# A change to a kernel

A Trainium2 kernel in Tile for eight cores. Each change is traced through the code before it is run; then its result is given, and at the end why.

## The inputs

From the reference program:

~~~python
kernel_name = 'mk_early_fusion_d1_tok_img256_r4_fdeaf4'
~~~

The reference program's inputs, by name, type and shape, before any split over the cores:

~~~text
x: bfloat16 [8, 64, 128, 64]
txt: bfloat16 [8, 32, 64]
L0_tok_W: bfloat16 [64, 1152]
L0_attn_w_qkv: bfloat16 [192, 64]
L0_attn_w_proj: bfloat16 [64, 64]
L0_attn_b_proj: bfloat16 [64]
L0_ffn_gate_w: bfloat16 [64, 8]
L0_ffn_gate_b: bfloat16 [8]
L0_ffn_W1: bfloat16 [8, 64, 128]
L0_ffn_b1: bfloat16 [8, 128]
L0_ffn_W2: bfloat16 [8, 128, 64]
L0_ffn_b2: bfloat16 [8, 64]
~~~

## The kernel

This version passes the check below. Lines that stand in the diff are not repeated here, as marked.

~~~python
import numpy as np
import concourse.bass as bass
import concourse.tile as tile
from concourse import mybir
F32 = mybir.dt.float32
F16 = mybir.dt.float16
BF16 = mybir.dt.bfloat16
I32 = mybir.dt.int32
ALU = mybir.AluOpType
ACTF = mybir.ActivationFunctionType
# ... lines 11 to 16 stand in the diff
def kernel(tc, ins, outs):
    nc = tc.nc
    x, txt = ins["x"], ins["txt"]
    out = outs[0]
    p = np.arange(16)[None, :]
    f = np.arange(9)[:, None]
    ang = 2 * np.pi * f * p / 16
    dft_np = np.concatenate([np.cos(ang) / 4, -np.sin(ang) / 4], 0).astype(np.float16)
# ... lines 25 to 30 stand in the diff
    c_const = nc.inline_tensor(const_np, name="c_const")
    with (
        tc.sbuf_pool(name="const", bufs=1) as cp,
        tc.sbuf_pool(name="work", bufs=2) as wk,
        tc.sbuf_pool(name="pp", bufs=4) as ppool,
        tc.psum_pool(name="ps", bufs=2) as ps,
        tc.psum_pool(name="pm", bufs=3) as pm,
        tc.psum_pool(name="po", bufs=1) as po,
        tc.manual_schedule(engines={ENG.PE, ENG.Activation, ENG.DVE, ENG.SP}),
    ):
        eps = cp.tile([128, 1], F32, name="eps")
        nc.vector.memset(eps[:], 1e-5)
        warm = cp.tile([128, 1], F32, name="warm")
        nc.scalar.activation(warm[:], eps[:], ACTF.Sqrt)
        dft = cp.tile([18, 16], F16, name="dft")
        nc.sync.dma_start(out=dft[:], in_=c_dft[:, :])
        wf = cp.tile([18, 64, 64], BF16, name="wf")
        nc.sync.dma_start(out=wf[:], in_=ins["L0_tok_W"][:, :].rearrange("d (r c) -> r d c", r=18))
# ... lines 49 to 55 stand in the diff
        nc.gpsimd.dma_start(out=wqkv[:], in_=ins["L0_attn_w_qkv"][:, :].rearrange("(s r) c -> r s c", s=3))
        tx = cp.tile([32, 64], BF16, name="tx")
        nc.gpsimd.dma_start(out=tx[:], in_=txt[0])
        xs = cp.tile([128, 17, 4, 64], BF16, name="xs")
        xv = x[0].rearrange("c (n h j) v -> h c n (j v)", n=16, h=2, j=4)
        xsf = xs[:].rearrange("p n j v -> p n (j v)")
# ... lines 62 to 78 stand in the diff
        nc.sync.dma_start(out=b2[:], in_=ins["L0_ffn_b2"][:, :])
        wqT = cp.tile([64, 4, 32], BF16, name="wqT")
        wkT = cp.tile([64, 4, 32], BF16, name="wkT")
        nc.vector.memset(wqT[:], 0.0)
        nc.vector.memset(wkT[:], 0.0)
        vbd = cp.tile([128, 4, 17], F16, name="vbd")
        nc.vector.memset(vbd[:], 0.0)
        kbd = cp.tile([128, 4, 32], BF16, name="kbd")
        nc.vector.memset(kbd[:], 0.0)
        qbd = cp.tile([128, 4, 32], BF16, name="qbd")
        nc.vector.memset(qbd[:], 0.0)
        nmx = cp.tile([128, 1056], BF16, name="nmx")
        nc.vector.memset(nmx[:], 0.0)
        kone = cp.tile([128, 1], F32, name="kone")
# ... lines 93 to 100 stand in the diff
            nc.gpsimd.memset(vbd[32 * h:32 * h + 32, h, 16:17], 1.0)
        wvT = cp.tile([64, 64], BF16, name="wvT")
# ... lines 103 to 114 stand in the diff
        h_sb = cp.tile([128, 9, 64], F32, name="h_sb")
        h1 = cp.tile([128, 9, 64], F32, name="h1")
        obs = {
            0: cp.tile([128, 5, 64], BF16, name="ob0"),
# ... lines 119 to 125 stand in the diff
            P = src.shape[0]
            st = wk.tile([128, 4, 6], F32, name="st" + tag, tag="st")
            mv = wk.tile([128, 4, 2], F32, name="mv" + tag, tag="mv", bufs=4)
            for i in range(n):
                nc.vector.bn_stats(st[:P, i, :], src[:, i, :])
            for i in range(n):
                nc.vector.bn_aggr(mv[:P, i, :], st[:P, i, :])
            return mv
        def rstd_act(mv, P, n, tag):
            v = wk.tile([128, 4], F32, name="v" + tag, tag="v")
            y = wk.tile([128, 4], F32, name="y" + tag, tag="y", bufs=4)
            nc.scalar.activation(v[:P, :n], mv[:P, :n, 1], ACTF.Sqrt, bias=eps[:P])
            nc.vector.reciprocal(y[:P, :n], v[:P, :n])
            return y
        def rstd_dve(mv, P, n, tag):
            v = wk.tile([128, 4], F32, name="v" + tag, tag="v")
            y = wk.tile([128, 4], F32, name="y" + tag, tag="y", bufs=4)
            t = wk.tile([128, 4], F32, name="t" + tag, tag="t")
            ti = wk.tile([128, 4], I32, name="ti" + tag, tag="ti")
            nc.vector.tensor_scalar(v[:P, :n], mv[:P, :n, 1], 1e-5, None, op0=ALU.add)
            nc.vector.tensor_scalar(ti[:P, :n], v[:P, :n].bitcast(I32), 1, None, op0=ALU.logical_shift_right)
            nc.vector.tensor_scalar(y[:P, :n].bitcast(I32), ti[:P, :n], -1.0, float(0x5F3759DF), op0=ALU.mult, op1=ALU.add)
            for _ in range(2):
                nc.vector.tensor_tensor(t[:P, :n], y[:P, :n], y[:P, :n], op=ALU.mult)
                nc.vector.scalar_tensor_tensor(t[:P, :n], t[:P, :n], -0.5, v[:P, :n], op0=ALU.mult, op1=ALU.mult)
                nc.vector.scalar_tensor_tensor(y[:P, :n], t[:P, :n], 1.5, y[:P, :n], op0=ALU.add, op1=ALU.mult)
            return y
        def apply(src, dst, mv, y, i0, n):
            P = src.shape[0]
            for i in range(n):
                d, sr = dst[:, i], src[:, i, :]
                if len(d.shape) == 3:
                    sr = sr.unsqueeze(1).to_broadcast([P, 2, 64])
                nc.vector.tensor_scalar(d, sr, mv[:P, i0 + i, 0:1], y[:P, i0 + i:i0 + i + 1], op0=ALU.subtract, op1=ALU.mult)
        def transposes(src, n, tag):
            P = src.shape[0]
            tp = misc([64, 512], F16, "tp" + tag)
# ... lines 163 to 183 stand in the diff
        nc.vector.tensor_scalar(wqT[:, :, 1:17], wt[:, 0, :].rearrange("p (h d) -> p h d", h=4), 0.25, None, op0=ALU.mult)
        nc.vector.tensor_copy(wkT[:, :, 1:17], wt[:, 1, :].rearrange("p (h d) -> p h d", h=4))
        wq2 = wqT[:].rearrange("p h d -> p (h d)")
        wk2 = wkT[:].rearrange("p h d -> p (h d)")
        gr = misc([64, 2, 64], F32, "gr")
        for i, w in enumerate((wqT, wkT)):
            wd = cp.tile([64, 64], BF16, name=f"wd{i}")
            nc.gpsimd.tensor_copy(wd[:].rearrange("p (h d) -> p h d", h=4), w[:, :, 1:17])
            nc.tensor.matmul(gr[:, i, :], lhsT=wd[:], rhs=wd[:], start=True, stop=True)
        nc.vector.tensor_copy(wvT[:], wt[:, 2, :])
        nc.vector.tensor_copy(h_sb[0:32, 8, :], tx[:])
# ... lines 195 to 211 stand in the diff
        rs = cp.tile([64, 1], F32, name="rs")
        nc.vector.tensor_reduce(rs[:], gk[:], axis=AX.X, op=ALU.add)
        hself = cp.tile([64, 4], F32, name="hself")
        nc.gpsimd.tensor_copy(hself[:], hsel)
# ... lines 216 to 239 stand in the diff
            kB = cp.tile([128, 1056], BF16, name="kB")
            hc = cp.tile([128, 2, 64], F32, name="hcB")
# ... lines 242 to 248 stand in the diff
                apply(hc[:], hb[:], mv, y, 0, 2)
                tp = transposes(hb[:], 2, f"B{c}")
                nc.vector.tensor_copy(hnB[:, 256 * c:256 * c + 256], tp[:, 0:256])
            nc.vector.tensor_copy(hnB[:, 1024:1056], hnT[:, 1024:1056])
            for lo in (0, 352, 704):
                qk = ps.tile([128, 2, 512], F32, tag="s", name=f"qkB{lo}")
                nc.tensor.matmul(qk[:, 0, 0:352], lhsT=wq2, rhs=hnB[:, lo:lo + 352], start=True, stop=True)
                nc.tensor.matmul(qk[:, 1, 0:352], lhsT=wk2, rhs=hnB[:, lo:lo + 352], start=True, stop=True)
                nc.vector.tensor_copy(qB[:, lo:lo + 352], qk[:, 0, 0:352])
                nc.vector.tensor_copy(kB[:, lo:lo + 352], qk[:, 1, 0:352])
            nm = cp.tile([128, 4, 32], BF16, name="nmB")
            nc.vector.memset(nm[:], 0.0)
            ma = cp.tile([128, 2], F32, name="maB")
            for t in range(9):
                P = 32 if t == 8 else 128
                for h in range(4):
                    r = slice(32 * h, 32 * h + 32)
                    lq = qB[r, 128 * t:128 * t + P]
                    s = ps.tile([128, 2, 512], F32, tag="s", name=f"sB{t}_{h}")
                    for j in range(2):
                        nc.tensor.matmul(s[0:P, j, :], lhsT=lq, rhs=kB[r, 512 * j:512 * j + 512], start=True, stop=True)
                    s2 = misc([128, 32], F32, f"sxB{t}_{h}")
                    nc.tensor.matmul(s2[0:P], lhsT=lq, rhs=kB[r, 1024:1056], start=True, stop=True)
                    nc.vector.tensor_reduce(ma[0:P, 0:1], s[0:P].rearrange("p a b -> p (a b)"), axis=AX.X, op=ALU.max)
                    nc.vector.tensor_reduce(ma[0:P, 1:2], s2[0:P], axis=AX.X, op=ALU.max)
                    nc.vector.tensor_tensor(ma[0:P, 0:1], ma[0:P, 0:1], ma[0:P, 1:2], op=ALU.max)
                    nc.vector.tensor_scalar(nm[0:P, h, 0:1], ma[0:P, 0:1], -1.0, None, op0=ALU.mult)
                nt = misc([128, 128], BF16, f"ntB{t}")
                nc.tensor.transpose(nt[:, 0:P], nm[0:P].rearrange("p h d -> p (h d)"), identb[0:P, 0:P])
# ... lines 278 to 296 stand in the diff
                nc.tensor.matmul(vp[:, t, :], lhsT=hnT[:, 256 * c + 128 * t:256 * c + 128 * t + 128], rhs=wvT[:], start=True, stop=True)
            nc.vector.tensor_copy(va[:, 2 * c:2 * c + 2, :, 0:16], vp[:].rearrange("p t (h d) -> p t h d", h=4))
        kbd2 = kbd[:].rearrange("p h d -> p (h d)")
        qbd2 = qbd[:].rearrange("p h d -> p (h d)")
        def front_text():
            qk_t = misc([128, 128], F32, "qk_t")
            tcols = hnT[:, 1024:1056]
            nc.tensor.matmul(qk_t[:, 0:32], lhsT=wq2, rhs=tcols, start=True, stop=True)
            nc.tensor.matmul(qk_t[:, 32:64], lhsT=wk2, rhs=tcols, start=True, stop=True)
            for h in range(4):
                r = slice(32 * h, 32 * h + 32)
                nc.tensor.matmul(qk_t[r, 64:80], lhsT=tcols, rhs=wvT[:, 16 * h:16 * h + 16], start=True, stop=True)
            for h in range(4):
                r = slice(32 * h, 32 * h + 32)
                nc.vector.tensor_tensor(qbd[r, h, :], qk_t[r, 0:32], nmx[r, 1024:1056], op=ALU.add)
                nc.vector.tensor_scalar(kbd[r, h, :], qk_t[r, 32:64], kone[r], None, op0=ALU.add)
                nc.vector.tensor_copy(vbd[r, h, 0:16], qk_t[r, 64:80])
            wp = misc([64, 64], BF16, "wp")
            nc.tensor.transpose(wp[:], wpn[:], identb[0:64, 0:64])
# ... lines 316 to 333 stand in the diff
        COL = {0: 0, 2: 512, 3: 768, 1: 1024}
        o_ps = {}
        started = set()
        def av(c, idx, lhsT, rhs):
            if c not in o_ps:
                o_ps[c] = po.tile([128, 4, 4, 17], F32, tag="o", name=f"o{c}")
            nc.tensor.matmul(o_ps[c][idx], lhsT=lhsT, rhs=rhs, start=c not in started, stop=False, skip_group_check=True)
            started.add(c)
        class Unit:
            def __init__(self, c, qt, nq, kts, hp):
                self.a = (c, qt, nq, kts, hp)
            def S(self):
# ... lines 346 to 355 stand in the diff
                nc.scalar.activation(self.p[:], self.s[:], ACTF.Exp)
            def AV(self):
                c, qt, nq, kts, hp = self.a
                w = 128 * nq
                for j in range(2):
                    h = 2 * hp + j
                    for ki, kt in enumerate(kts):
                        for t in range(nq):
                            av(c, np.s_[:, qt + t - T0[c], h, :], self.p[:, j, w * ki + 128 * t:w * ki + 128 * t + 128], va[:, kt, h, :])
        class TextKeys:
            def __init__(self, c):
                self.c = c
            def S(self):
                c = self.c
                w = 128 * NT[c]
                self.s = ps.tile([128, 512], F32, tag="s", name=f"sx{c}")
                nc.tensor.matmul(self.s[:, 0:w], lhsT=kbd2, rhs=q_sb[:, COL[c]:COL[c] + w], start=True, stop=True)
            def E(self):
                w = 128 * NT[self.c]
                self.p = ppool.tile([128, 512], BF16, tag="pt", name=f"px{self.c}")
                nc.scalar.activation(self.p[:, 0:w], self.s[:, 0:w], ACTF.Exp)
            def AV(self):
                for t in range(NT[self.c]):
                    av(self.c, np.s_[:, t, :, :], self.p[:, 128 * t:128 * t + 128], vbd[:])
        class TextQueries:
            def S(self):
                self.s = ps.tile([128, 8, 128], F32, tag="s", name="st")
                for kt in range(8):
                    nc.tensor.matmul(self.s[:, kt, :], lhsT=k_sb[:, 128 * kt:128 * kt + 128], rhs=qbd2, start=True, stop=True)
                self.s2 = misc([128, 128], F32, "stt")
                nc.tensor.matmul(self.s2[:], lhsT=kbd2, rhs=qbd2, start=True, stop=True)
            def E(self):
                self.p = ppool.tile([128, 8, 128], BF16, tag="pt", name="ptx")
                nc.scalar.activation(self.p[:], self.s[:], ACTF.Exp)
                self.p2 = ppool.tile([128, 128], BF16, tag="ptt", name="ptt", bufs=1)
                nc.scalar.activation(self.p2[:], self.s2[:], ACTF.Exp)
            def AV(self):
                for h in range(4):
# ... lines 394 to 400 stand in the diff
            rc = wk.tile([128, 16], F32, name=f"rc{c}", tag="rc")
            ov = o[0:P, 0:n].rearrange("p t h d -> p (t h) d")
            nc.vector.reciprocal(rc[0:P, 0:4 * n], ov[:, :, 16])
            on = wk.tile([128, 4, 64], F16, name=f"on{c}", tag="on")
# ... lines 405 to 435 stand in the diff
            z = wk.tile([128, 4, 8], F32, name=f"z{c}", tag="z")
# ... lines 437 to 443 stand in the diff
            nc.vector.tensor_scalar(dn[0:P, 0:n], th[0:P, 0:n], -1.0, 1.0, op0=ALU.mult, op1=ALU.add)
            nc.vector.reciprocal(dn[0:P, 0:n], dn[0:P, 0:n])
            nc.vector.scalar_tensor_tensor(th[0:P, 0:n], th[0:P, 0:n], 1.0, dn[0:P, 0:n], op0=ALU.add, op1=ALU.mult)
            sm = wk.tile([128, 4], F32, name=f"sm{c}", tag="sm")
            nc.vector.tensor_reduce(sm[0:P, 0:n], th[0:P, 0:n], axis=AX.X, op=ALU.add)
            nc.vector.reciprocal(sm[0:P, 0:n], sm[0:P, 0:n])
            nc.vector.tensor_tensor(th[0:P, 0:n], th[0:P, 0:n], mk[0:P, 0:n], op=ALU.mult)
# ... lines 451 to 467 stand in the diff
            def up(self):
                P, c0 = self.P, COL[self.c] + self.P * self.t
                self.s = ps.tile([128, 2, 4, 128], F32, tag="s", name="m" + self.n)
                for e in range(8):
                    j = e % 2
                    nc.tensor.matmul(self.s[:, j, e // 2, 0:P], lhsT=w1c[64 * j:64 * j + 64, e, :], rhs=x2T[64 * j:64 * j + 64, c0:c0 + P], start=True, stop=True)
            def gelu(self):
                P = self.P
                self.hid = wk.tile([128, 2, 4, 128], BF16, name="hid" + self.n, tag="hid", bufs=5)
                nc.scalar.activation(self.hid[:, :, :, 0:P], self.s[:, :, :, 0:P], ACTF.Gelu)
            def down(self):
                P = self.P
                self.y = misc([128, 8, 64], F32, "y" + self.n)
                for e in range(8):
                    nc.tensor.matmul(self.y[0:P, e, :], lhsT=self.hid[:, e % 2, e // 2, 0:P], rhs=w2[:, e, :], start=True, stop=True)
            def scale(self):
# ... lines 484 to 498 stand in the diff
            F = 320 if c == 0 else 64 * n
            every = cp.tile([128, 8, F], BF16, name=f"every{c}")
            with tc.collective(replica_groups=[list(range(8))], shared_outs=[every[:]], sems=1) as cc:
# ... lines 502 to 510 stand in the diff
        for kts in ((0, 1),):
            units += [Unit(0, 0, 2, kts, 0), Unit(0, 0, 2, kts, 1), Unit(0, 2, 2, kts, 0), Unit(0, 2, 2, kts, 1)]
        for kt in range(2, 8):
# ... lines 514 to 537 stand in the diff
        front_v(0)
# ... lines 539 to 599 stand in the diff
~~~

## The check

Each version is built for the chip and then run in the instruction-level simulator with its race detector on. The run must end, and the outputs must be finite and agree with the reference within bounds. A version can fail by a data race, a semaphore race, a deadlock, NaN or inf, wrong values, a read of memory that it has not written, or a refusal by the build. The simulator fills memory that was never written with NaN and refuses most reads of bytes that still belong to an earlier tile. Tile gives a tile its slot at its first write; tiles of one tag take their slots in the order in which the code first writes them, while other ready work may be reordered; a deadlock over slots is found when the kernel is built.

## Change 1, to the kernel above

~~~diff
--- before.py
+++ after.py
@@ -11,6 +11,7 @@
 AX = mybir.AxisListType
 ENG = mybir.EngineType
 SAFE = (74.0 / 64.0) ** 2
+SHIFT = 0.125
 def input_shard_spec():
     m = ("core_a", "core_b", "hbm")
     return {"x": (m, None, None, None), "txt": (m, None, None)}
@@ -25,6 +26,7 @@
     const_np = np.zeros((128, 324), np.float16)
     const_np[:, 0:128] = np.eye(128)
     const_np[0:64, 128:192] = const_np[0:64, 192:256] = np.eye(64) - 1.0 / 64
+    const_np[64, 128:256] = 1.0 / (64 * SHIFT)
     const_np[0:64, 256:320] = np.kron(np.eye(4), np.ones((16, 16)))
     const_np[0:64, 320:324] = np.kron(np.eye(4), np.ones((16, 1)))
     c_dft = nc.inline_tensor(dft_np, name="c_dft")
@@ -49,7 +51,7 @@
         cst = cp.tile([128, 324], F16, name="cst")
         nc.gpsimd.dma_start(out=cst[:], in_=c_const[:, :])
         ident = cst[:, 0:128]
-        cen = cst[0:64, 128:256]
+        cen = cst[0:65, 128:256]
         hmask = cst[0:64, 256:320]
         hsel = cst[0:64, 320:324]
         wqkv = cp.tile([64, 3, 64], BF16, name="wqkv")
@@ -62,17 +64,15 @@
         for lo, hi in ((0, 5), (5, 9), (9, 16)):
             for h in range(2):
                 nc.sync.dma_start(out=xsf[64 * h:64 * h + 64, lo:hi], in_=xv[h][:, lo:hi])
-        w1r = cp.tile([64, 1024], BF16, name="w1r")
-        b1r = cp.tile([1, 1024], BF16, name="b1r")
-        nc.sync.dma_start(out=w1r[:].rearrange("k (e m) -> k e m", e=8), in_=ins["L0_ffn_W1"][:, :, :].rearrange("e k m -> k e m"))
-        nc.sync.dma_start(out=b1r[:].rearrange("k (e m) -> k e m", e=8), in_=ins["L0_ffn_b1"][:, :].unsqueeze(0))
+        w1r = cp.tile([65, 1032], BF16, name="w1r")
+        nc.sync.dma_start(out=w1r[0:64, 0:1024].rearrange("k (e m) -> k e m", e=8), in_=ins["L0_ffn_W1"][:, :, :].rearrange("e k m -> k e m"))
+        nc.sync.dma_start(out=w1r[64:65, 0:1024].rearrange("k (e m) -> k e m", e=8), in_=ins["L0_ffn_b1"][:, :].unsqueeze(0))
+        nc.sync.dma_start(out=w1r[0:64, 1024:1032], in_=ins["L0_ffn_gate_w"][:, :])
+        nc.sync.dma_start(out=w1r[64:65, 1024:1032], in_=ins["L0_ffn_gate_b"][:].unsqueeze(0))
         wpn = cp.tile([64, 64], BF16, name="wpn")
         nc.sync.dma_start(out=wpn[:], in_=ins["L0_attn_w_proj"][:, :])
         wpa = cp.tile([65, 64], BF16, name="wpa")
         nc.sync.dma_start(out=wpa[64:65, :], in_=ins["L0_attn_b_proj"][:].unsqueeze(0))
-        gwa = cp.tile([65, 8], BF16, name="gwa")
-        nc.sync.dma_start(out=gwa[0:64, :], in_=ins["L0_ffn_gate_w"][:, :])
-        nc.sync.dma_start(out=gwa[64:65, :], in_=ins["L0_ffn_gate_b"][:].unsqueeze(0))
         w2 = cp.tile([128, 8, 64], BF16, name="w2")
         nc.sync.dma_start(out=w2[:], in_=ins["L0_ffn_W2"][:, :, :].rearrange("e k m -> k e m"))
         b2 = cp.tile([8, 64], BF16, name="b2")
@@ -93,8 +93,8 @@
         nc.vector.memset(kone[:], 0.0)
         for h in range(4):
             nc.vector.memset(kone[32 * h:32 * h + 1, :], 1.0)
-        on64 = cp.tile([1, 128], BF16, name="on64")
-        nc.gpsimd.memset(on64[:], 1.0 / 64)
+        qm = cp.tile([128, 4, 1024], BF16, name="qm")
+        nc.vector.memset(qm[:], 0.0)
         va = cp.tile([128, 8, 4, 17], F16, name="va")
         nc.gpsimd.memset(va[:, :, :, 16:17], 1.0)
         for h in range(4):
@@ -103,12 +103,10 @@
         for h in range(2):
             nc.gpsimd.tensor_copy(xs[64 * h:64 * h + 64, 16], xs[64:128, 15, 3:4, :].to_broadcast([64, 4, 64]))
         oT = cp.tile([65, 1056], F16, name="oT")
-        nc.gpsimd.memset(oT[64:65, :], 1.0)
-        x2g = cp.tile([65, 1056], F16, name="x2g")
-        nc.gpsimd.memset(x2g[64:65, :], 1.0)
         identb = cp.tile([128, 128], BF16, name="identb")
         x2T = cp.tile([128, 1056], F16, name="x2T")
         w1c = cp.tile([128, 8, 128], F16, name="w1c")
+        gwc = cp.tile([64, 8], F16, name="gwc")
         hnT = cp.tile([64, 1056], F16, name="hnT")
         q_sb = cp.tile([128, 1024], BF16, name="q_sb")
         k_sb = cp.tile([128, 1024], BF16, name="k_sb")
@@ -119,7 +117,6 @@
             2: cp.tile([128, 2, 64], BF16, name="ob2"),
             3: cp.tile([128, 2, 64], BF16, name="ob3"),
         }
-        nc.gpsimd.memset(obs[0][:, 4, :], 0.0)
         def misc(shape, dt, name):
             return pm.tile(shape, dt, tag="m", name=name)
         def stats(src, n, tag):
@@ -163,21 +160,23 @@
             for i in range(n):
                 nc.tensor.transpose(tp[:, i * P:(i + 1) * P], src[:, i, :], ident[0:P, 0:P])
             return tp
-        M = cp.tile([128, 2, 4, 64], F16, name="M")
-        mp = misc([128, 32, 16], F32, "mp")
-        for dd in range(32):
-            nc.tensor.matmul(mp[:, dd, :], lhsT=wf[:, 2 * dd:2 * dd + 2, :].rearrange("r a c -> r (a c)"), rhs=dft[:], start=True, stop=True)
-        mpv = mp[:].rearrange("p d (b h j) -> p h d b j", b=2, h=2, j=4)
-        Mv = M[:].rearrange("p b j (d t) -> p t h d b j" if False else "p b j (d t) -> p t d b j", t=2)
+        M = cp.tile([128, 2, 2, 2, 4, 16], F16, name="M")
+        for g in range(2):
+            mp = misc([128, 16, 16], F32, f"mp{g}")
+            for dd in range(16):
+                d = 32 * g + 2 * dd
+                nc.tensor.matmul(mp[:, dd, :], lhsT=wf[:, d:d + 2, :].rearrange("r a c -> r (a c)"), rhs=dft[:], start=True, stop=True)
+            mpv = mp[:].rearrange("p d (b h j) -> p h b j d", b=2, h=2, j=4)
+            for d2 in range(2):
+                for h in range(2):
+                    src = mpv[64 * d2:64 * d2 + 64, h]
+                    dst = M[64 * h:64 * h + 64, g, d2]
+                    if g == 0:
+                        nc.vector.tensor_copy(dst, src)
+                    else:
+                        nc.scalar.copy(dst, src)
+        Mv = M[:].rearrange("p g t b j d -> p b j g d t")
         nc.vector.tensor_copy(identb[:], ident)
-        for h in range(2):
-            for d2 in range(2):
-                src = mpv[64 * d2:64 * d2 + 64, h]
-                dst = Mv[64 * h:64 * h + 64, d2]
-                if d2 == 0:
-                    nc.vector.tensor_copy(dst, src)
-                else:
-                    nc.scalar.copy(dst, src)
         wt = misc([64, 4, 64], BF16, "wt")
         for s in range(3):
             nc.tensor.transpose(wt[:, s, :], wqkv[:, s, :], identb[0:64, 0:64])
@@ -195,17 +194,17 @@
         mvt = stats(h_sb[0:32, 8:9, :], 1, "t")
         yt = rstd_act(mvt, 32, 1, "t")
         hnt = wk.tile([32, 1, 64], F16, name="hnt", tag="hnt")
-        def tokens(c, hp, i0):
-            for t in range(2):
-                for a in range(2):
-                    k = 0
-                    for b in range(2):
-                        for j in range(4):
-                            nc.tensor.matmul(hp[64 * a:64 * a + 64, i0 + t, :], lhsT=xs[:, 4 * c + 2 * a + t + b, j, :], rhs=M[:, b, j, :], start=(k == 0), stop=(k == 7))
-                            k += 1
+        def tokens(tiles, hp):
+            for t, i in enumerate(tiles):
+                k = 0
+                for b in range(2):
+                    for j in range(4):
+                        for a in range(2):
+                            n = 4 * a + i if i < 4 else 8 + 4 * ((i - 4) // 2) + 2 * a + i % 2
+                            nc.tensor.matmul(hp[64 * a:64 * a + 64, t, :], lhsT=xs[:, n + b, j, :], rhs=Mv[:, b, j], start=(k == 0), stop=(k == 7))
+                        k += 1
         hp01 = misc([128, 4, 64], F32, "hp01")
-        tokens(0, hp01, 0)
-        tokens(1, hp01, 2)
+        tokens(range(4), hp01)
         gk = cp.tile([64, 64], F32, name="gk")
         nc.vector.tensor_tensor(gk[:], gr[:, 1, :], hmask, op=ALU.mult)
         nc.vector.tensor_tensor(gk[:], gr[:, 0, :], gk[:], op=ALU.mult)
@@ -216,24 +215,26 @@
         apply(h_sb[0:32, 8:9, :], hnt[:], mvt, yt, 0, 1)
         fs = misc([1, 4], F32, "fs")
         nc.tensor.matmul(fs[:], lhsT=rs[:], rhs=hself[:], start=True, stop=True)
-        fm = cp.tile([1, 1], F32, name="fm")
-        nc.vector.tensor_reduce(fm[:], fs[:], axis=AX.X, op=ALU.max)
-        flag = cp.tile([1, 1], I32, name="flag")
-        nc.vector.tensor_scalar(flag[:], fm[:], SAFE, None, op0=ALU.is_gt)
-        unsafe = nc.values_load(flag[0:1, 0:1], engines=(ENG.PE, ENG.DVE), min_val=0, max_val=1)
         mv01 = stats(hp01[:], 4, "f01")
         nc.scalar.copy(h_sb[:, 0:4, :], hp01[:])
         y01 = rstd_act(mv01, 128, 4, "f01")
         nc.scalar.activation(warm[:], eps[:], ACTF.Exp)
         hn01 = wk.tile([128, 4, 64], F16, name="hn01", tag="hn")
         apply(hp01[:], hn01[:], mv01, y01, 0, 4)
+        fm = cp.tile([1, 1], F32, name="fm")
+        nc.vector.tensor_reduce(fm[:], fs[:], axis=AX.X, op=ALU.max)
+        flag = cp.tile([1, 1], I32, name="flag")
+        nc.vector.tensor_scalar(flag[:], fm[:], SAFE, None, op0=ALU.is_gt)
+        hp23 = misc([128, 4, 64], F32, "hp23")
+        tokens(range(4, 8), hp23)
+        nc.scalar.copy(h_sb[:, 4:8, :], hp23[:])
         we = ps.tile([128, 2, 512], F32, tag="s", name="we")
         for j in range(2):
-            nc.tensor.matmul(we[:, j, :], lhsT=cen, rhs=w1r[:, 512 * j:512 * j + 512], start=True, stop=False)
-            nc.tensor.matmul(we[:, j, :], lhsT=on64[:], rhs=b1r[:, 512 * j:512 * j + 512], start=False, stop=True)
+            nc.tensor.matmul(we[:, j, :], lhsT=cen, rhs=w1r[:, 512 * j:512 * j + 512], start=True, stop=True)
         nc.scalar.copy(w1c[:].rearrange("p e m -> p (e m)"), we[:].rearrange("p j m -> p (j m)"))
         tpt = transposes(hnt[:], 1, "t")
         nc.vector.tensor_copy(hnT[:, 1024:1056], tpt[:, 0:32])
+        unsafe = nc.values_load(flag[0:1, 0:1], engines=(ENG.PE, ENG.DVE), min_val=0, max_val=1)
         def row_maxima():
             hnB = cp.tile([64, 1056], F16, name="hnB")
             qB = cp.tile([128, 1056], BF16, name="qB")
@@ -242,7 +243,7 @@
             hb = cp.tile([128, 2, 64], F16, name="hbB")
             for c in range(4):
                 hp = misc([128, 2, 64], F32, f"hpB{c}")
-                tokens(c, hp, 0)
+                tokens((2 * c, 2 * c + 1), hp)
                 nc.vector.tensor_copy(hc[:], hp[:])
                 mv = stats(hc[:], 2, f"B{c}")
                 y = rstd_dve(mv, 128, 2, f"B{c}")
@@ -278,19 +279,28 @@
                 nc.vector.tensor_copy(nmx[:, 128 * t:128 * t + P], nt[:, 0:P])
         with tc.If(unsafe > 0):
             row_maxima()
+        nc.gpsimd.memset(oT[64:65, :], 1.0)
+        nc.gpsimd.memset(obs[0][:, 4, :], 0.0)
         def front_T(c, hn):
             tp = transposes(hn, 2, f"f{c}")
             nc.vector.tensor_copy(hnT[:, 256 * c:256 * c + 256], tp[:, 0:256])
-        def front_qk(c, act):
+        def front_qk(c, fast):
             cols = slice(256 * c, 256 * c + 256)
-            qk = misc([128, 2, 256], F32, f"qk{c}")
-            nc.tensor.matmul(qk[:, 0, :], lhsT=wq2, rhs=hnT[:, cols], start=True, stop=True)
-            nc.tensor.matmul(qk[:, 1, :], lhsT=wk2, rhs=hnT[:, cols], start=True, stop=True)
-            if act:
-                nc.scalar.activation(k_sb[:, cols], qk[:, 1, :], ACTF.Identity, bias=kone[:])
-            nc.vector.tensor_tensor(q_sb[:, cols], qk[:, 0, :], nmx[:, cols], op=ALU.add)
-            if not act:
-                nc.vector.tensor_scalar(k_sb[:, cols], qk[:, 1, :], kone[:], None, op0=ALU.add)
+            qp = misc([128, 256], F32, f"qp{c}")
+            nc.tensor.matmul(qp[:], lhsT=wq2, rhs=hnT[:, cols], start=True, stop=True)
+            kp = misc([128, 256], F32, f"kp{c}")
+            nc.tensor.matmul(kp[:], lhsT=wk2, rhs=hnT[:, cols], start=True, stop=True)
+            if fast:
+                nc.scalar.activation(k_sb[:, cols], kp[:], ACTF.Identity, bias=kone[:])
+                for h in range(2):
+                    r = slice(32 * h, 32 * h + 32)
+                    nc.vector.tensor_tensor(qm[r, h, cols], qp[r], nmx[r, cols], op=ALU.add)
+            else:
+                nc.vector.tensor_scalar(k_sb[:, cols], kp[:], kone[:], None, op0=ALU.add)
+            nc.vector.tensor_tensor(q_sb[:, cols], qp[:], nmx[:, cols], op=ALU.add)
+            for h in range(2 if fast else 0, 4):
+                r = slice(32 * h, 32 * h + 32)
+                nc.gpsimd.tensor_copy(qm[r, h, cols], q_sb[r, cols])
         def front_v(c):
             vp = misc([128, 2, 64], F32, f"vp{c}")
             for t in range(2):
@@ -316,18 +326,23 @@
             nc.vector.tensor_copy(wpa[0:64, :], wp[:])
         def gen_front23():
             mv = stats(h_sb[:, 4:8, :], 4, "f23")
-            yield
             y = rstd_dve(mv, 128, 4, "f23")
+            yield 1
             hn = wk.tile([128, 4, 64], F16, name="hn23", tag="hn")
             apply(h_sb[:, 4:8, :], hn[:], mv, y, 0, 4)
-            yield
+            yield 2
             for c in (2, 3):
                 front_T(c, hn[:, 2 * c - 4:2 * c - 2, :])
-                yield
+                yield 1
                 front_qk(c, False)
-                yield
-                front_v(c)
-                yield
+                yield 1
+            front_v(2)
+            front_v(3)
+            yield 1
+            wg = misc([128, 8], F32, "wg")
+            nc.tensor.matmul(wg[:], lhsT=cen, rhs=w1r[:, 1024:1032], start=True, stop=True)
+            nc.vector.tensor_copy(gwc[:], wg[0:64, :])
+            yield 1
             front_text()
         T0 = {0: 0, 2: 4, 3: 6, 1: 8}
         NT = {0: 4, 2: 2, 3: 2, 1: 1}
@@ -346,10 +361,9 @@
                 c, qt, nq, kts, hp = self.a
                 w = 128 * nq
                 self.s = ps.tile([128, 2, 512], F32, tag="s", name=f"s{c}_{qt}_{kts[0]}_{hp}")
-                for j in range(2):
-                    r = slice(64 * hp + 32 * j, 64 * hp + 32 * j + 32)
-                    for ki, kt in enumerate(kts):
-                        nc.tensor.matmul(self.s[:, j, w * ki:w * ki + w], lhsT=k_sb[r, 128 * kt:128 * kt + 128], rhs=q_sb[r, 128 * qt:128 * qt + w], start=True, stop=True)
+                for ki, kt in enumerate(kts):
+                    for j in range(2):
+                        nc.tensor.matmul(self.s[:, j, w * ki:w * ki + w], lhsT=k_sb[:, 128 * kt:128 * kt + 128], rhs=qm[:, 2 * hp + j, 128 * qt:128 * qt + w], start=True, stop=True)
             def E(self):
                 c, qt, nq, kts, hp = self.a
                 self.p = ppool.tile([128, 2, 512], BF16, tag="pt", name=f"p{c}_{qt}_{kts[0]}_{hp}")
@@ -394,7 +408,7 @@
                     for kt in range(8):
                         av(1, np.s_[0:32, 0, h, :], self.p[:, kt, 32 * h:32 * h + 32], va[:, kt, h, :])
                     av(1, np.s_[0:32, 0, h, :], self.p2[:, 32 * h:32 * h + 32], vbd[:, h, :])
-        cws = {}
+        cws, cwTs, cwBs = {}, {}, {}
         def post(c):
             n, P, t0, col = NT[c], (32 if c == 1 else 128), T0[c], COL[c]
             o = o_ps[c]
@@ -405,31 +419,30 @@
             nc.vector.tensor_tensor(
                 on[0:P, 0:n].rearrange("p t (h d) -> p (t h) d", h=4), ov[:, :, 0:16],
                 rc[0:P, 0:4 * n].unsqueeze(2).to_broadcast([P, 4 * n, 16]), op=ALU.mult)
-            yield
+            yield 1
             tp = transposes(on[0:P, 0:n], n, f"o{c}")
             nc.vector.tensor_copy(oT[0:64, col:col + n * P], tp[:, 0:n * P])
-            yield
+            yield 1
             pj = misc([128, 4, 64], F32, f"pj{c}")
             for t in range(n):
                 nc.tensor.matmul(pj[0:P, t, :], lhsT=oT[:, col + P * t:col + P * t + P], rhs=wpa[:], start=True, stop=True)
             h1c = h1[0:P, t0:t0 + n, :]
             nc.vector.tensor_tensor(h1c, pj[0:P, 0:n, :], h_sb[0:P, t0:t0 + n, :], op=ALU.add)
             mv = stats(h1c, n, f"p{c}")
-            yield
+            yield 2
             y = rstd_dve(mv, P, n, f"p{c}")
-            yield
+            yield 2
             xn = wk.tile([128, 4, 2, 64], F16, name=f"xn{c}", tag="xn")
             apply(h1c, xn[0:P, 0:n], mv, y, 0, n)
-            yield
+            yield (2 if n == 4 else 1)
             tx2 = misc([128, 512], F16, f"tx{c}")
             for i in range(n):
                 nc.tensor.transpose(tx2[:, i * P:(i + 1) * P], xn[0:P, i].rearrange("p a d -> p (a d)"), ident[0:P, 0:P])
-            nc.vector.tensor_scalar(x2T[:, col:col + n * P], tx2[:, 0:n * P], 1.0, None, op0=ALU.add)
-            nc.vector.tensor_copy(x2g[0:64, col:col + n * P], tx2[0:64, 0:n * P])
-            yield
+            nc.vector.tensor_scalar(x2T[:, col:col + n * P], tx2[:, 0:n * P], SHIFT, None, op0=ALU.add)
+            yield 1
             g = misc([128, 4, 8], F32, f"g{c}")
             for t in range(n):
-                nc.tensor.matmul(g[0:P, t, :], lhsT=x2g[:, col + P * t:col + P * t + P], rhs=gwa[:], start=True, stop=True)
+                nc.tensor.matmul(g[0:P, t, :], lhsT=x2T[0:64, col + P * t:col + P * t + P], rhs=gwc[:], start=True, stop=True)
             m8 = wk.tile([128, 4, 8], F32, name=f"m8{c}", tag="m8")
             for t in range(n):
                 nc.vector.max(m8[0:P, t, :], g[0:P, t, :])
@@ -437,7 +450,7 @@
             nc.vector.tensor_tensor(z[0:P, 0:n], g[0:P, 0:n], m8[0:P, 0:n, 0:1].to_broadcast([P, n, 8]), op=ALU.subtract)
             mk = wk.tile([128, 4, 8], F32, name=f"mk{c}", tag="mk")
             nc.vector.tensor_tensor(mk[0:P, 0:n], g[0:P, 0:n], m8[0:P, 0:n, 1:2].to_broadcast([P, n, 8]), op=ALU.is_ge)
-            yield
+            yield 1
             th = wk.tile([128, 4, 8], F32, name=f"th{c}", tag="th")
             nc.scalar.activation(th[0:P, 0:n], z[0:P, 0:n], ACTF.Tanh, scale=0.5)
             dn = wk.tile([128, 4, 8], F32, name=f"dn{c}", tag="dn")
@@ -451,17 +464,20 @@
             cw = cp.tile([128, 4, 8], F16, name=f"cw{c}")
             nc.vector.tensor_tensor(cw[0:P, 0:n], th[0:P, 0:n], sm[0:P, 0:n].unsqueeze(2).to_broadcast([P, n, 8]), op=ALU.mult)
             cws[c] = cw
-            yield
+            yield 2
             ct = misc([8, 512], F16, f"ct{c}")
             for t in range(n):
                 nc.tensor.transpose(ct[:, P * t:P * t + P], cw[0:P, t, :], ident[0:P, 0:P])
-            cwT = wk.tile([8, 512], F16, name=f"cwT{c}", tag="cwT")
+            cwT = cp.tile([8, 512], F16, name=f"cwT{c}")
             nc.vector.tensor_copy(cwT[:, 0:n * P], ct[:, 0:n * P])
-            yield
-            bb = misc([128, 4, 64], F32, f"bb{c}")
-            for t in range(n):
-                nc.tensor.matmul(bb[0:P, t, :], lhsT=cwT[:, P * t:P * t + P], rhs=b2[:], start=True, stop=True)
-            nc.vector.tensor_tensor(h1c, bb[0:P, 0:n, :], h1c, op=ALU.add)
+            cwTs[c] = cwT
+            w = 32 if c == 1 else 256
+            if c < 2:
+                cd = nc.dram_tensor(f"cw_dram{c}", [8, w], F16)
+                nc.sync.dma_start(out=cd[:, :], in_=cwT[:, 0:w])
+                cwB = cp.tile([128, 8, w], F16, name=f"cwB{c}")
+                nc.sync.dma_start(out=cwB[:], in_=cd[:, :].unsqueeze(0).to_broadcast([128, 8, w]))
+                cwBs[c] = cwB
         class Moe:
             def __init__(self, c, t):
                 self.c, self.t, self.P, self.n = c, t, (32 if c == 1 else 128), f"{c}_{t}"
@@ -484,15 +500,31 @@
                 P = self.P
                 self.ys = wk.tile([128, 8, 64], BF16, name="ys" + self.n, tag="ys", bufs=3)
                 nc.vector.tensor_tensor(self.ys[0:P], self.y[0:P], cws[self.c][0:P, self.t, :].unsqueeze(2).to_broadcast([P, 8, 64]), op=ALU.mult)
+            def start_acc(self):
+                P = self.P
+                self.a = misc([128, 64], F32, "acc" + self.n)
+                nc.tensor.matmul(self.a[0:P], lhsT=cwTs[self.c][:, P * self.t:P * self.t + P], rhs=b2[:], start=True, stop=False)
             def acc(self):
                 P = self.P
-                self.a = misc([128, 64], F32, "acc" + self.n)
+                self.start_acc()
                 for e in range(8):
-                    nc.tensor.matmul(self.a[0:P], lhsT=identb[0:P, 0:P], rhs=self.ys[0:P, e, :], start=(e == 0), stop=(e == 7))
+                    nc.tensor.matmul(self.a[0:P], lhsT=identb[0:P, 0:P], rhs=self.ys[0:P, e, :], start=False, stop=(e == 7))
+            def pool_scale(self):
+                P = self.P
+                self.hs = wk.tile([128, 2, 4, 128], BF16, name="hs" + self.n, tag="hs", bufs=2)
+                cw = cwBs[self.c][:, :, P * self.t:P * self.t + P].rearrange("p (m j) q -> p j m q", j=2)
+                for j in range(2):
+                    nc.gpsimd.tensor_tensor(self.hs[:, j, :, 0:P], self.hid[:, j, :, 0:P], cw[:, j], op=ALU.mult)
+            def direct(self):
+                P = self.P
+                self.start_acc()
+                for e in range(8):
+                    nc.tensor.matmul(self.a[0:P], lhsT=self.hs[:, e % 2, e // 2, 0:P], rhs=w2[:, e, :], start=False, stop=(e == 7))
             def fin(self):
                 P, c, t = self.P, self.c, self.t
                 ob = obs[0][0:P, 4, :] if c == 1 else obs[c][:, t, :]
                 nc.vector.tensor_tensor(ob, self.a[0:P], h1[0:P, T0[c] + t, :], op=ALU.add)
+        ov0 = out[:, 0:1024, :].rearrange("r (v s a t) d -> s a v r (t d)", v=64, s=2, a=2, t=4)
         ovr = out[:, 0:1024, :].rearrange("r (v q a t) d -> q a v r (t d)", v=64, q=4, a=2, t=2)
         def ship(c):
             n = NT[c]
@@ -502,9 +534,9 @@
                 (recv,) = cc.sems
                 inc = cc.remote_dma_broadcast_einops(every[:], obs[c][:].rearrange("p t d -> p (t d)"), remote_sem=recv, repeat="R p f -> S p R f")
                 cc.wait_inc(recv, inc, acquire=[every[:]])
-            for q in range(n // 2):
-                for a in range(2):
-                    nc.sync.dma_start(out=ovr[T0[c] // 2 + q][a], in_=every[64 * a:64 * a + 64, :, 128 * q:128 * q + 128])
+            for a in range(2):
+                dst = ov0[0][a] if c == 0 else ovr[c][a]
+                nc.sync.dma_start(out=dst, in_=every[64 * a:64 * a + 64, :, 0:64 * n])
             if c == 0:
                 nc.sync.dma_start(out=out[:, 1024:1056, :].rearrange("r p d -> p r d"), in_=every[0:32, :, 256:320])
         units = []
@@ -514,24 +546,30 @@
             units += [Unit(0, 0, 4, (kt,), 0), Unit(0, 0, 4, (kt,), 1)]
         units += [TextKeys(0)]
         e0 = len(units)
+        units += [TextQueries()]
+        e1 = len(units)
         units += [Unit(2, 4, 2, (0, 1), 0), Unit(2, 4, 2, (0, 1), 1), TextKeys(2)]
         for k in range(2, 8, 2):
             units += [Unit(2, 4, 2, (k, k + 1), 0), Unit(2, 4, 2, (k, k + 1), 1)]
         e2 = len(units)
-        units += [TextQueries()]
-        e1 = len(units)
         units += [Unit(3, 6, 2, (0, 1), 0), Unit(3, 6, 2, (0, 1), 1), TextKeys(3)]
         for k in range(2, 8, 2):
             units += [Unit(3, 6, 2, (k, k + 1), 0), Unit(3, 6, 2, (k, k + 1), 1)]
+        fill = []
+        def advance():
+            for e in list(fill):
+                e[1] -= 1
+                if e[1] <= 0:
+                    w = next(e[0], None)
+                    if w is None:
+                        fill.remove(e)
+                    else:
+                        e[1] = w
         front_T(0, hn01[:, 0:2, :])
         front_T(1, hn01[:, 2:4, :])
         front_qk(0, True)
         units[0].S()
-        front_qk(1, False)
-        hp23 = misc([128, 4, 64], F32, "hp23")
-        tokens(2, hp23, 0)
-        tokens(3, hp23, 2)
-        nc.vector.tensor_copy(h_sb[:, 4:8, :], hp23[:])
+        front_qk(1, True)
         units[0].E()
         units[1].S()
         units[1].E()
@@ -539,61 +577,90 @@
         front_v(1)
         units[0].AV()
         units[2].S()
-        fill = [gen_front23()]
+        fill.append([gen_front23(), 0])
         nu = len(units)
         for u in range(2, nu):
             if u + 1 < nu:
                 units[u + 1].S()
             units[u].E()
             units[u - 1].AV()
-            if u == e0:
-                fill.append(post(0))
-            if u == e2:
-                fill.append(post(2))
-            if u == e1:
-                fill.append(post(1))
-            for g in list(fill):
-                if next(g, StopIteration) is StopIteration:
-                    fill.remove(g)
+            for c, e in ((0, e0), (1, e1), (2, e2)):
+                if u == e:
+                    fill.append([post(c), 0])
+            advance()
         A = [Moe(1, 0)] + [Moe(0, t) for t in range(4)] + [Moe(2, 0), Moe(2, 1)]
         B = [Moe(3, 0), Moe(3, 1)]
-        A[0].up()
+        ab = A + B
+        p3 = post(3)
+        ab[0].up()
         units[-1].AV()
-        A[1].up()
+        ab[1].up()
+        next(p3)
+        advance()
+        ab[0].gelu()
+        ab[0].pool_scale()
+        next(p3)
+        advance()
+        ab[1].gelu()
+        ab[1].pool_scale()
+        ab[2].up()
+        next(p3)
+        advance()
+        ab[0].direct()
+        ab[0].fin()
+        ab[2].gelu()
+        ab[2].pool_scale()
+        ab[3].up()
+        next(p3)
+        advance()
+        ab[3].gelu()
+        ab[4].up()
+        ab[3].down()
+        ab[3].scale()
+        next(p3)
+        advance()
+        ab[4].gelu()
+        ab[5].up()
+        ab[4].down()
+        ab[4].scale()
+        next(p3)
         while fill:
-            for g in list(fill):
-                if next(g, StopIteration) is StopIteration:
-                    fill.remove(g)
-        p3 = post(3)
-        next(p3)
-        all_ = A + B
-        na = len(A)
-        for i in range(na):
-            A[i].gelu()
-            if i < 7:
-                next(p3)
-            A[i].down()
-            if i + 2 < na + 2:
-                all_[i + 2].up()
-            A[i].scale()
-            if i > 0:
-                A[i - 1].acc()
-                A[i - 1].fin()
-            if i == 5:
-                ship(0)
-        A[-1].acc()
-        A[-1].fin()
-        ship(2)
-        for m in B:
-            m.gelu()
+            advance()
+        ab[5].gelu()
+        ab[6].up()
+        next(p3)
+        ab[3].acc()
+        ab[3].fin()
+        ab[5].down()
+        ab[5].scale()
+        ab[6].gelu()
+        ab[7].up()
+        ab[4].acc()
+        ab[4].fin()
+        ab[1].direct()
+        ab[1].fin()
+        next(p3)
+        ab[7].gelu()
+        ab[8].up()
+        ab[6].down()
+        ab[6].scale()
+        ab[5].acc()
+        ab[5].fin()
+        ab[2].direct()
+        ab[2].fin()
+        ship(0)
+        ab[8].gelu()
         for _ in p3:
             pass
-        B[0].down()
-        B[0].scale()
-        B[1].down()
-        B[1].scale()
-        B[0].acc()
-        B[0].fin()
-        B[1].acc()
-        B[1].fin()
+        ab[7].down()
+        ab[7].scale()
+        ab[6].acc()
+        ab[6].fin()
+        ship(2)
+        ab[8].down()
+        ab[8].scale()
+        ab[7].acc()
+        ab[7].fin()
+        ab[8].acc()
+        ab[8].fin()
         ship(3)
~~~

### Trace

1. Hunks, in order.
- Constants: `SHIFT = 0.125`; row 64 of `const_np[:, 128:256]` becomes 0.125; `cen` grows to 65 rows.
- Weights: `w1r` becomes [65, 1032] with b1 and the gate columns; `b1r`, `gwa`, `on64` and `x2g` go.
- `qm` [128, 4, 1024] BF16 is added and zeroed; `gwc` is added; the memsets of `oT` row 64 and `obs[0][:, 4, :]` move after the If.
- `M` is rebuilt from two PSUM tiles `mp0` and `mp1`; `tokens` gets a new tile order.
- `hp23` and the flag load move; `hp23` is copied by ACT.
- `front_qk` uses tiles `qp` and `kp`, and fills `qm`; `Unit.S` uses K=128.
- `gen_front23`: yields carry delays, `front_v` moves behind both `front_qk` calls, `wg` is added.
- `post`: delays, `SHIFT`, `gwc`; `cwT` is in `cp`; a DRAM bounce makes `cwB`.
- `Moe`: `start_acc`, `pool_scale`, `direct`; `ship` uses `ov0`.
- Unit order: TextQueries before chunk 2; new `advance`; the tail is rewritten.

2. Bias algebra. `we` = cen.T @ w1r gives the centred W1 plus b·0.125, since 1/(64·0.125) = 0.125. `x2T` carries xn + 0.125: the centred columns cancel the shift, and 64·0.125·0.125·b = b. The gate works alike through `w1r[:, 1024:1032]`. Row 64 of `w1r` is written by both `w1r[64:65, ...]` DMAs, so all 65 rows are filled.

3. `M`. For g=1, dd=3, d = 38, and the output partition is 64·d2 + c. `dst = M[64 * h:64 * h + 64, g, d2]` is [64, 2, 4, 16], and the source `mpv[..., h]` is b, j, d of the same sizes. `Mv[:, b, j]` runs g, d, t with column 32g + 2d + t, which is channel order. `mp0` is read by DVE only and `mp1` by ACT only, each from its own bank.

4. Can the interleaved groups in `tokens` clear each other? For each (b, j), a=0 writes partitions 0-63 and a=1 writes 64-127. The Trainium skill (PSUM) says a first matmul clears bits over the bank times the quadrants it writes; these are quadrants 0-1 and 2-3. They are disjoint. Slot t=1 starts after t=0 has its eight products, and clearing bits leaves data alone.

5. Token order. Tile i<4 holds n = 4a + i; `ov0` with s=0 gives n = 4a + t. Tile 7, a=1, gives 8+4+2+1 = 15, and b=1 reads index 16, which `xs[..., 16]` holds. `ovr[c][a]` with c=2 covers n = 8..11 and c=3 covers 12..15. Consistent. `row_maxima` calls pairs (2c, 2c+1), matching its 256-column chunks.

6. `qm`. The memset zeroes everything, then head h's 32 rows are written; the other rows multiply `k_sb` rows by zero, and `k_sb` has all 128 rows from `wk2`. `units[0].S` needs heads 0 and 1 of columns 0:256, written in `front_qk(0, True)`. Operands of the Pool copies are `qm` and `q_sb`, both SBUF, so legal.

7. Does `gen_front23` still write before the units read? Reads bind to what was emitted earlier, so program order decides. Unit indices: 0-3 use kts (0, 1); kt=2 is 4, 5; kt=3 is 6, 7; kt=4 is 8, 9; kt=5 is 10, 11; kt=6 is 12, 13; kt=7 is 14, 15; TextKeys(0) is 16. In trip u the order is `units[u + 1].S()`, `units[u].E()`, `units[u - 1].AV()`, then `advance()`. The entry begins at `[gen_front23(), 0]`.
- u=2: counter -1, stats and y, yield 1.
- u=3: counter 0, apply, yield 2.
- u=4: counter 1, nothing.
- u=5: `front_T(2)`, yield 1.
- u=6: `front_qk(2)`, yield 1.
- u=7: `front_T(3)`.
- u=8: `front_qk(3)`.
- u=9: `front_v(2)`, `front_v(3)`.
- u=10: `wg`. u=11: `front_text`.

8. Keys. `units[8].S` (kt=4, columns 512:640) is emitted at the start of u=7; `front_qk(2)` came at the end of u=6. `units[12].S` (kt=6) is emitted at u=11, after u=8. TextKeys(0).S at u=15 follows `front_text`. All in time.

9. Values. `units[8].AV` is emitted in u=9 as `units[u - 1].AV()`, before that trip's `advance()`. It runs `av(..., va[:, kt, h, :])` with kt=4 and h=0, 1: seventeen columns. Who has written `va[:, 4, h, 0:16]` by then? The only value writes are `nc.vector.tensor_copy(va[:, 2 * c:2 * c + 2, :, 0:16], ...)` in `front_v(c)`. So far c=0 and c=1 have run, covering kt 0-3. The memset `nc.gpsimd.memset(va[:, :, :, 16:17], 1.0)` covers column 16 only.

10. Does an earlier version of the schedule explain it? The old generator yielded after every piece: stats u=2, y and apply u=3, `front_T(2)` u=4, `front_qk(2)` u=5, `front_v(2)` u=6, three trips before the AV of u=9. The change costs one skipped trip (`yield 2`), and puts `front_T(3)` and `front_qk(3)` ahead of `front_v(2)`: three trips in all, which lands `front_v(2)` at the end of u=9, a few lines too late.

11. Can the machine reorder and save it? The matmul precedes the copy in program order, so the dependency recorded is the copy waiting for the matmul's read, not the reverse. `va` is in `cp` with one slot and one name, so the 64 columns of kt=4 read for heads 0 and 1 (16 values each) were never written. The only unwritten unit is index 8: `units[9].AV` at u=10 already follows `front_v`. One unit is enough, because those products accumulate into `o0` for every query of chunk 0.

12. Remaining places. `po` has one slot: `o1` is first written at u=18, after `post(0)` emitted its reads at u=17; `o2` at u=19 after `post(1)` at u=18; `o3` at u=28 after `post(2)` at u=27. `cwBs[0]` and `cwBs[1]` are made by the call at u=29 for both chunks, before `ab[0].pool_scale()`. `ab[7].up()` follows seven `next(p3)`, and `x2T` for chunk 3 is written in the sixth.

13. `cd` is a plain `nc.dram_tensor` written by one SP DMA and read by the next. The Trainium skill (DMA) says the same queue does not order a read behind an earlier write, so a semaphore wait is needed; whether one is generated for this tensor no printed line decides. It is only a possible fault.

14. Weighing. The read of `va[:, 4, 0:2, 0:16]` happens on every schedule, before any tail code. It should be met first, as an unwritten read whose NaN fill would otherwise spread through `o0`. The forecast is a failure by a read of memory never written.

Verdict before the run: it reads memory that it has not written, or goes out of bounds (chance of passing: 4 in 100).

### Result

The version read memory that it had not written, or went out of bounds.

~~~text
concourse.bass_interp.WorkerFailure: Worker process crashed during simulation: 1 (exit code 1), 2 (exit code 1), 3 (exit code 1), 4 (exit code 1), 5 (exit code 1), 6 (exit code 1), 7 (exit code 1), 8 (exit code 1)
Worker 1 raised RuntimeError: Attempt to read data for sbuf tensor va_168 (id: 27) accessed memory that's partially uninitialized
(The other workers' errors are in this exception's `raised`, and on stderr.)
~~~

## Trying a fix

Step 9 found this fault. The message's `va_168`, "partially uninitialized", is the tile `va`, of which kt=4 holds only the memset column 16 when `units[8].AV` is emitted in trip u=9. `front_v(2)` must therefore come by the end of u=8; `front_v(3)` is already in time for `units[12].AV` at u=13.

~~~diff
--- before.py
+++ after.py
@@ -336,6 +336,7 @@
                 yield 1
                 front_qk(c, False)
+                if c == 3:
+                    front_v(2)
                 yield 1
-            front_v(2)
             front_v(3)
             yield 1
~~~

`front_v(2)` now ends trip u=8, behind both `front_qk` calls, so kt 4 and 5 are written before `units[8].AV`. No other piece changes its trip. `vp2` follows `tp`, `qp3` and `kp3` through the three `pm` slots, each with its readers already emitted, so no deadlock is expected. The first fault may have hidden a race over `cd` or a numeric miss in the new gate, which is the remaining risk. Chance of passing: 82 in 100.

The patched version passed the check.

The run confirms that `front_v(2)` at the end of u=8 is early enough, and it shows no second fault behind the first. It proves no hunk of the change alone, and the patched version was not run on a chip. The patch cures the fault: the value columns are really written before they are read. It gives up keeping both `front_v` calls in one trip. No other printed place needs the same repair.

## Why change 1 failed

The rule is that for most reads, as for this one of `va`, the bytes of an SBUF tensor must be written before they are read, and here it comes from the message itself. The message does not name the reading instruction. The patch that passed moves only `front_v(2)`, and in the failing version the matmuls of `units[8].AV` are the only reads of its columns that are emitted before it. Before the change, `front_v(c)` followed `front_qk` chunk by chunk, which kept the values ahead of their readers.

A chip would be harmed (not run): the matmul would multiply leftover SBUF bytes and add them into `o0`.

The trace in hindsight. Step 9 decided it, and the counts of steps 7, 8, 10 and 12 hold when recounted.

Step 11 is false where it says "the 64 columns of kt=4 read for heads 0 and 1 (16 values each) were never written". Two heads of 16 make 32 columns; 64 is the count over all four heads, and heads 2 and 3 belong to `units[9]`, which in the failing version reads them at u=10, after `front_v(2)`.

Step 13's doubt about `cd` stays open for the chip: the patched version keeps those lines, and the race detector reported nothing on them, which is no proof for a chip.

To carry over. When a hand-stepped generator is regrouped or given skipped trips, recount for each producer the trip in which it is emitted against the first consumer's trip, including whether the consumer stands before or after the advance within that trip.
